# A change to a kernel

A Trainium2 kernel in raw Bass. Each change is traced through the code before it is run; then its result is given, and at the end why.

## The inputs

The reference program's inputs, by name, type and shape:

~~~text
x: float32 [32, 256, 256]
cond_1024: float32 [32, 256]
L0_cond_Wx: float32 [256, 256]
L0_cond_Wh: float32 [256, 256]
L1_cond_W: float32 [256, 256]
L1_cond_V: float32 [256, 256]
L1_cond_alpha: float32 [256]
L2_cond_W_router: float32 [8, 512]
L2_cond_router_bias: float32 [8]
L2_cond_s_w1: float32 [2, 512, 256]
L2_cond_s_w3: float32 [2, 512, 256]
L2_cond_s_w2: float32 [2, 256, 512]
L2_cond_r_w1: float32 [8, 256, 256]
L2_cond_r_w2: float32 [8, 256, 256]
L3_cond_conv_b: float32 [256]
L3_cond_Wp: float32 [256, 128]
L3_cond_bp: float32 [128]
L3_cond_Ws: float32 [256, 64]
L3_cond_bs: float32 [64]
L3_cond_A_log: float32 [64]
L3_cond_dt_log: float32 [64]
L3_cond_Wo: float32 [64, 256]
L3_cond_bo: float32 [256]
~~~

## The kernel

This version passes the check below. Parts that the changes do not touch are left out, as marked.

~~~python
from contextlib import ExitStack
import concourse.bass as bass
from concourse import mybir
ALU = mybir.AluOpType
ACT = mybir.ActivationFunctionType
AX_X = mybir.AxisListType.X
F32 = mybir.dt.float32
F16 = mybir.dt.float16
U32 = mybir.dt.uint32
P = 128
B, T, D = 32, 256, 256
KD = D // P
N_SHARED, FF_SHARED = 2, 512
N_ROUTED, FF_ROUTED = 8, 256
N_STATE = 64
TAPS = B
STEPS = 8
TOK = STEPS * B
CHUNKS = T // STEPS
PAIRS = CHUNKS // 2
PAIR = 2 * TOK
HIST = (TAPS - 1) * B
QB = TOK // P
SHARED_UNITS = N_SHARED * FF_SHARED // (2 * P)
UNITS = SHARED_UNITS + N_ROUTED
BANKS = 4
LAG = 4
CHAIN_AT = 1
W_SCALE = 64.0
H_SCALE = 16.0
Y_SCALE = 1.0 / (W_SCALE * H_SCALE)
LAYER = 4.0
HIDS = 3
SPLITS = 6
GATE_OPS = 22
TAP_OPS = KD * TAPS
POST_OPS = 5
_SMALL = [
# ... lines 39 to 45 left out
SMALL = {}
# ... lines 47 to 50 left out
SMALL_COLS = _at
FIRST_COLS = SMALL["w"][0]
# ... lines 53 to 55 left out
BIG_COLS = RW2 + N_ROUTED * KD * FF_ROUTED
STAGE = 2048
STAGES = BIG_COLS // STAGE
A_LO = 0.8187307530779818
A_HI = 0.9607894391523232
def last_user(m):
    use = lambda j: 2 * j + 1 if j < SHARED_UNITS else SHARED_UNITS + j
    before = use(m) - BANKS
    if before < 0:
        before += 2 * SHARED_UNITS + N_ROUTED
        return (before // 2 if before < 2 * SHARED_UNITS else before - SHARED_UNITS) - UNITS
    return before // 2 if before < 2 * SHARED_UNITS else before - SHARED_UNITS
def taps_at(slot):
    first, n = LAG, 2 * UNITS + 1 - LAG
    at = lambda j: max(0, min(TAP_OPS, TAP_OPS * j // n))
    return range(at(slot - first), at(slot - first + 1))
class Turn:
    def __init__(self, i):
        self.i = i
    def chunk(self, offset):
        return self.i * 2 + offset
    def has(self, offset):
        return not isinstance(self.i, int) or 0 <= 2 * self.i + offset < CHUNKS
    def at(self, i):
        return isinstance(self.i, int) and self.i == i
    def has_pair(self, offset):
        return not isinstance(self.i, int) or 0 <= self.i + offset < PAIRS
FIRST_TURN, LAST_TURN = 3, PAIRS - 1
TURNS = PAIRS + 3
def run_turns(engine, body, first=FIRST_TURN, last=LAST_TURN):
    for i in range(first):
        body(Turn(i))
    with engine.Fori(first, last + 1) as i:
        body(Turn(i))
    for i in range(last + 1, TURNS):
        body(Turn(i))
def wait(engine, sem, value):
    if not isinstance(value, int) or value > 0:
        engine.wait_ge(sem, value)
def build(nc: bass.Bass, x_t: bass.AP, small_w: bass.AP, big_w: bass.AP, out_t: bass.AP, gates_dram: bass.AP):
    with ExitStack() as ctx:
        def sb(name, shape, dt=F32):
            return ctx.enter_context(nc.sbuf_tensor(name, shape, dt))
        def psum(name, shape):
            return ctx.enter_context(nc.psum_tensor(name, shape, F32))
        def sem(name):
            return ctx.enter_context(nc.semaphore(name))
# ... lines 103 to 120 left out
        proj, skip = part("proj", k=KD, n=2 * N_STATE), part("skip", k=KD, n=N_STATE)
        w_out = part("out")
        proj_bias, skip_bias = part("proj_bias"), part("skip_bias")
        out_bias, conv_bias = part("out_bias"), part("conv_bias")
# ... lines 125 to 147 left out
        w_out_dt = sb("w_out_dt", [N_STATE, D])
        x_in = [sb(f"x_in{p}", [P, KD, TOK]) for p in range(2)]
# ... lines 150 to 159 left out
        hid = [sb(f"hid{j}", [P, 2, TOK]) for j in range(HIDS)]
        hid_hi = [sb(f"hid_hi{j}", [P, 2, TOK], F16) for j in range(SPLITS)]
# ... lines 162 to 183 left out
        hist = sb("hist", [P, KD, HIST + PAIR])
        conv = sb("conv", [P, KD, PAIR])
        z_b = sb("z_b", [N_STATE, PAIR])
        c_t = sb("c_t", [N_STATE, PAIR])
        u_t = sb("u_t", [N_STATE, PAIR])
        z_abs = sb("z_abs", [N_STATE, PAIR])
        z_exp = sb("z_exp", [N_STATE, PAIR])
        z_ln = sb("z_ln", [N_STATE, PAIR])
# ... lines 192 to 194 left out
        y_t = sb("y_t", [N_STATE, PAIR])
        out_sb = [sb(f"out_sb{q}", [P, KD, TOK]) for q in range(2)]
# ... lines 197 to 199 left out
        ps_misc = psum("ps_misc", [P, KD, TOK])
# ... lines 201 to 207 left out
        x_loaded = [sem(f"x_loaded{p}") for p in range(2)]
        x_hi_done, x_lo_done = sem("x_hi_done"), sem("x_lo_done")
        rnn_sums, h_ready, h_hi_done, h_lo_done = sem("rnn_sums"), sem("h_ready"), sem("h_hi_done"), sem("h_lo_done")
        x1_done, x1_hi_done, x1_lo_done = sem("x1_done"), sem("x1_hi_done"), sem("x1_lo_done")
        spike_sums, membrane, spiked = sem("spike_sums"), sem("membrane"), sem("spiked")
        x2_done, x2_hi_done, x2_lo_done = sem("x2_done"), sem("x2_hi_done"), sem("x2_lo_done")
        router_sums, gate_ops, scored = sem("router_sums"), sem("gate_ops"), sem("scored")
# ... lines 215 to 217 left out
        evacuated, gated = sem("evacuated"), sem("gated")
        hi_done, lo_done, summed = sem("hi_done"), sem("lo_done"), sem("summed")
        x3_done, hist_half, hist_ready = sem("x3_done"), sem("hist_half"), sem("hist_ready")
        taps_done = sem("taps_done")
        post_sums, post_copied, post_act = sem("post_sums"), sem("post_copied"), sem("post_act")
        post_ops, out_sums, out_done = sem("post_ops"), sem("out_sums"), sem("out_done")
        out_stored = sem("out_stored")
        cols = [slice(s * B, (s + 1) * B) for s in range(STEPS)]
        halves = [slice(q * TOK, (q + 1) * TOK) for q in range(2)]
        PREP_OPS = 19
        block = ctx.enter_context(nc.Block())
        @block.sync
        def _(sp):
            sp.dma_start(small[:, 0:FIRST_COLS], small_w[:, 0:FIRST_COLS]).then_inc(first_loaded, 16)
            for c in range(2):
                sp.dma_start(x_in[c][:], x_t[:, :, c * TOK:(c + 1) * TOK]).then_inc(x_loaded[c], 16)
            sp.dma_start(small[:, FIRST_COLS:], small_w[:, FIRST_COLS:]).then_inc(small_loaded, 16)
            for j in range(STAGES):
                if j >= 2:
                    sp.wait_ge(stage_hi, j - 1)
                    sp.wait_ge(stage_lo, j - 1)
                sp.dma_start(stage[:, j % 2, :], big_w[:, j * STAGE:(j + 1) * STAGE]).then_inc(stage_loaded[j % 2], 16)
            def turn(t):
                for hf in range(2):
                    if t.has(hf - 2):
                        c = t.chunk(hf - 2)
                        sp.wait_ge(gate_ops, GATE_OPS * (c + 1))
                        sp.dma_start(gates_dram[hf].rearrange("(q p) e -> p q e", p=P), gates[hf][:]).then_inc(gates_stored, 16)
                        sp.wait_ge(gates_stored, 16 * (c + 1))
                        if t.at(1) and hf == 0:
                            sp.wait_ge(stage_lo, STAGES)
                        wait(sp, gated, N_ROUTED * (c - 1))
                        sp.dma_start(gates_all[hf], gates_dram[hf].rearrange("(o n) e -> o n e", o=1).broadcast_to((P, TOK, N_ROUTED))).then_inc(gates_loaded[hf], 16)
                    if hf == 0 and t.has_pair(-3):
                        for q in range(2):
                            n = t.chunk(q - 6)
                            sp.wait_ge(out_done, KD * (n + 1))
                            sp.dma_start(out_t[:, :, bass.ds(n * TOK, TOK)], out_sb[q][:]).then_inc(out_stored, 16)
                    if t.has(hf) and t.has(hf + 2):
                        c = t.chunk(hf)
                        sp.wait_ge(x1_done, c + 1)
                        sp.dma_start(x_in[hf][:], x_t[:, :, bass.ds((c + 2) * TOK, TOK)]).then_inc(x_loaded[hf], 16)
            run_turns(sp, turn, last=LAST_TURN - 1)
            sp.wait_ge(out_stored, 16 * CHUNKS)
        @block.tensor
        def _(pe):
            PASSES = ((0, 0), (0, 1), (1, 0))
            def products(out, pairs, first=True):
                last = None
                for j, (w, v) in enumerate(pairs):
                    last = nc.tensor.matmul(out, w, v, start=first and j == 0, stop=j == len(pairs) - 1, skip_group_check=True)
                return last
            def project(ps, out_cols, weights, data, data_cols, first):
                passes = PASSES if len(data) == 2 else ((0, 0), (1, 0))
                for mt in range(KD):
                    last = products(ps[:, mt, out_cols], [
                        (weights[a][:, k, mt * P:(mt + 1) * P], data[b][:, k, data_cols])
                        for k in range(KD) for a, b in passes], first=first and mt == 0)
                return last
            def unit_hidden(c, m, par):
                before = last_user(m)
                if before % UNITS < SHARED_UNITS:
                    wait(pe, evacuated, SHARED_UNITS * (c + before // UNITS) + before % UNITS + 1)
                else:
                    wait(pe, activated, UNITS * c + before + 1)
                split = x2_split[par]
                w = (w_hi, w_lo)
# ... lines 285 to 297 left out
            def unit_output(c, m):
# ... lines 299 to 308 left out
                last.then_inc(summed, 1)
            pe.wait_ge(small_loaded, 16)
            products(ps_misc[:, 0, 0:N_ROUTED], [(cond4[:, k, :], router[:, KD + k, :]) for k in range(KD)]).then_inc(cond_mm, 1)
            pe.wait_ge(rnn_weights, 1)
            every = slice(0, TOK)
            def turn(t):
                for hf in range(2):
                    for m in range(UNITS):
                        s = m - CHAIN_AT
                        if 0 <= s < STEPS and t.has(hf):
                            c = t.chunk(hf)
                            data, at = (cond_split, slice(0, B)) if t.at(0) and hf == 0 and s == 0 else (h_split[hf], cols[s])
                            wait(pe, h_lo_done, STEPS * c + s)
                            project(ps_rnn, cols[s], wh_split, data, at, first=False).then_inc(rnn_sums, 1)
                        if 0 <= s < STEPS and t.has(hf - 1):
                            c = t.chunk(hf - 1)
                            if t.at(0) and s == 0:
                                data, at = cond_split, slice(0, B)
                            else:
                                wait(pe, spiked, STEPS * c + s)
                                data, at = [spikes[1 - hf] if s else spikes[hf]], cols[s - 1]
                            project(ps_spike, cols[s], v_split, data, at, first=False).then_inc(spike_sums, 1)
                        if t.has(hf - 2):
                            c = t.chunk(hf - 2)
                            if m == 0:
                                if t.at(1) and hf == 0:
                                    pe.wait_ge(stage_lo, STAGES)
                                pe.wait_ge(x2_lo_done, c + 1)
                            unit_hidden(c, m, hf)
                        if m >= LAG and t.has(hf - 2):
                            unit_output(t.chunk(hf - 2), m - LAG)
                        if m < LAG and t.has(hf - 3):
                            unit_output(t.chunk(hf - 3), UNITS + m - LAG)
                        if m == 0 and t.has(hf - 2):
                            c = t.chunk(hf - 2)
                            wait(pe, gate_ops, GATE_OPS * (c - 1) + 1)
                            if hf == 1 and t.has_pair(-3):
                                pe.wait_ge(out_done, KD * t.chunk(-4))
                            for q in range(QB):
                                last = products(ps_misc[:, 0, q * N_ROUTED:(q + 1) * N_ROUTED],
                                                [(x2_split[hf][a][:, k, q * P:(q + 1) * P], router_split[b][:, k, :])
                                                 for k in range(KD) for a, b in PASSES], first=q == 0)
                            last.then_inc(router_sums, 1)
                        if m == 0 and t.has(hf):
                            c = t.chunk(hf)
                            pe.wait_ge(x_lo_done, c + 1)
                            wait(pe, h_ready, STEPS * c)
                            project(ps_rnn, every, wx_split, x_split[hf], every, first=True)
                        if m == 0 and t.has(hf - 1):
                            c = t.chunk(hf - 1)
                            if t.at(0):
                                pe.wait_ge(prep, PREP_OPS)
                            pe.wait_ge(x1_lo_done, c + 1)
                            wait(pe, spiked, STEPS * c)
                            project(ps_spike, every, w_spike_split, x1_split[1 - hf], every, first=True)
                        if hf == 0 and t.has_pair(-3):
                            j = t.i - 3
                            if m in (1, 2):
                                q = m - 1
                                if q == 0:
                                    pe.wait_ge(taps_done, TAP_OPS * (j + 1))
                                    if t.has(-2):
                                        pe.wait_ge(gate_ops, GATE_OPS * t.chunk(-2) + 1)
                                    else:
                                        pe.wait_ge(gate_ops, GATE_OPS * CHUNKS)
                                    wait(pe, out_done, KD * 2 * j)
                                else:
                                    pe.wait_ge(post_copied, 3 * (2 * j + 1))
                                products(ps_misc[:, 0, :], [(proj[:, k, :], conv[:, k, halves[q]]) for k in range(KD)])
                                products(ps_misc[0:N_STATE, 1, :], [(skip[:, k, :], hist[:, k, HIST + q * TOK:HIST + (q + 1) * TOK]) for k in range(KD)], first=False).then_inc(post_sums, 1)
                            if m in (8, 10):
                                q = (m - 8) // 2
                                if q == 0:
                                    pe.wait_ge(post_copied, 3 * (2 * j + 2))
                                    pe.wait_ge(post_ops, POST_OPS * (j + 1))
                                else:
                                    pe.wait_ge(out_done, KD * (2 * j + 1))
                                for mt in range(KD):
                                    last = products(ps_misc[:, mt, :], [(w_out_dt[:, mt * P:(mt + 1) * P], y_t[:, halves[q]])], first=mt == 0)
                                last.then_inc(out_sums, 1)
            run_turns(pe, turn)
        @block.scalar
        def _(act):
            nc.scalar.preload_act_table_set("natural_log_exp_and_others")
            act.wait_ge(small_loaded, 16)
            lg = logs[0:N_STATE, :]
            nc.scalar.activation(state_abs[:], lg, ACT.Abs).then_inc(prep_act, 1)
            act.wait_ge(prep_act, 1)
            nc.scalar.activation(state_exp[:], state_abs[:], ACT.Exp, scale=-1.0).then_inc(prep_act, 1)
            act.wait_ge(prep_act, 2)
            nc.scalar.activation(state_ln[:], state_exp[:], ACT.Ln, bias=1.0).then_inc(prep_act, 1)
            nc.scalar.preload_act_table_set("gelu_and_others")
            def weight_stage(j):
                act.wait_ge(stage_loaded[j % 2], 16 * (j // 2 + 1))
                nc.scalar.activation(w_hi[:, j * STAGE:(j + 1) * STAGE], stage[:, j % 2, :], ACT.Copy, scale=W_SCALE).then_inc(stage_hi, 1)
            def turn(t):
                for hf in range(2):
                    for m in range(UNITS):
# ... lines 407 to 409 left out
                        if m == 0 and t.has(hf):
                            act.wait_ge(x_loaded[hf], 16 * (t.i + 1))
                            nc.scalar.activation(x_split[hf][0][:], x_in[hf][:], ACT.Copy).then_inc(x_hi_done, 1)
                        if 0 <= s < STEPS and t.has(hf):
                            c = t.chunk(hf)
                            act.wait_ge(rnn_sums, STEPS * c + s + 1)
                            to, at = (hf, cols[s + 1]) if s < STEPS - 1 else (1 - hf, cols[0])
                            nc.scalar.activation(h_split[to][0][:, :, at], ps_rnn[:, :, cols[s]], ACT.Tanh, scale=1.0 / W_SCALE).then_inc(h_hi_done, 1)
                            if s == STEPS - 1:
                                wait(act, x1_done, c)
                            nc.scalar.activation(h_rnn[to][:, :, at], ps_rnn[:, :, cols[s]], ACT.Tanh, scale=1.0 / W_SCALE).then_inc(h_ready, 1)
                        if m == 0 and t.has(hf - 2):
                            nc.scalar.preload_act_table_set("silu_and_others")
                        if m == SHARED_UNITS and t.has(hf - 2) or hf == 0 and m == SHARED_UNITS and t.has_pair(-3):
                            nc.scalar.preload_act_table_set("gelu_and_others")
                        if t.has(hf - 2):
                            c = t.chunk(hf - 2)
                            if m == 1:
                                act.wait_ge(gate_ops, GATE_OPS * c + 1)
                                nc.scalar.activation(half_scores[:], logits[:], ACT.Tanh, scale=0.5).then_inc(scored, 1)
                            act.wait_ge(hidden, UNITS * c + m + 1)
                            if m < SHARED_UNITS:
                                wait(act, evacuated, SHARED_UNITS * c + m - 1)
                                nc.scalar.activation(act_f[m % 2][:], ps_hid[(2 * m) % BANKS][:], ACT.Silu, scale=1.0 / W_SCALE).then_inc(activated, 1)
                            else:
                                act.wait_ge(lo_done, UNITS * c + m - HIDS + 1)
                                nc.scalar.activation(hid[m % HIDS][:], ps_hid[(SHARED_UNITS + m) % BANKS][:], ACT.Gelu, scale=1.0 / W_SCALE).then_inc(activated, 1)
                        if m >= 1 and t.has(hf - 2) or m == 0 and t.has(hf - 3):
                            c = t.chunk(hf - 2) if m else t.chunk(hf - 3)
                            n = (m - 1) % UNITS
                            if n < SHARED_UNITS:
                                act.wait_ge(evacuated, SHARED_UNITS * c + n + 1)
                            else:
                                act.wait_ge(gated, N_ROUTED * c + n - SHARED_UNITS + 1)
                            wait(act, summed, UNITS * c + n - SPLITS + 1)
                            nc.scalar.activation(hid_hi[n % SPLITS][:], hid[n % HIDS][:], ACT.Copy).then_inc(hi_done, 1)
                        if m == 10 and t.has(hf):
                            c = t.chunk(hf)
                            act.wait_ge(x1_done, c + 1)
                            wait(act, spike_sums, STEPS * (c - 2) + 1)
                            nc.scalar.activation(x1_split[hf][0][:], x1[hf][:], ACT.Copy).then_inc(x1_hi_done, 1)
                        if m == 9 and t.has(hf - 1):
                            c = t.chunk(hf - 1)
                            act.wait_ge(x2_done, c + 1)
                            wait(act, hidden, UNITS * (c - 1))
                            nc.scalar.activation(x2_split[1 - hf][0][:], x2[1 - hf][:], ACT.Copy).then_inc(x2_hi_done, 1)
                        if hf == 0 and t.has_pair(-3):
                            j = t.i - 3
                            if m in (1, 2):
                                q = m - 1
                                act.wait_ge(post_sums, 2 * j + q + 1)
                                if q == 0:
                                    wait(act, post_ops, POST_OPS * j)
                                nc.scalar.activation(z_b[:, halves[q]], ps_misc[0:N_STATE, 0, :], ACT.Identity, bias=proj_bias[0:N_STATE, :]).then_inc(post_copied, 1)
                                nc.scalar.activation(c_t[:, halves[q]], ps_misc[N_STATE:P, 0, :], ACT.Tanh, bias=proj_bias[N_STATE:P, :]).then_inc(post_copied, 1)
                                nc.scalar.activation(u_t[:, halves[q]], ps_misc[0:N_STATE, 1, :], ACT.Identity, bias=skip_bias[0:N_STATE, :]).then_inc(post_copied, 1)
                            if m == 3:
                                act.wait_ge(post_copied, 3 * (2 * j + 2))
                                nc.scalar.activation(z_abs[:], z_b[:], ACT.Abs).then_inc(post_act, 1)
                                nc.scalar.preload_act_table_set("natural_log_exp_and_others")
                                act.wait_ge(post_act, 3 * j + 1)
                                nc.scalar.activation(z_exp[:], z_abs[:], ACT.Exp, scale=-1.0).then_inc(post_act, 1)
                                act.wait_ge(post_act, 3 * j + 2)
                                nc.scalar.activation(z_ln[:], z_exp[:], ACT.Ln, bias=1.0).then_inc(post_act, 1)
            run_turns(act, turn)
        @block.vector
        def _(dve):
            n_prep = [0]
            def prepared(ins):
                n_prep[0] += 1
                ins.then_inc(prep, 1)
                dve.wait_ge(prep, n_prep[0])
            n_rnn = [0]
            def split(halves_, source, scale, count):
                count(nc.vector.tensor_scalar(halves_[0][:], source, scale, None, ALU.mult))
                count(nc.vector.scalar_tensor_tensor(halves_[1][:], source, scale, halves_[0][:], ALU.mult, ALU.subtract))
            def rnn_prepared(ins):
                n_rnn[0] += 1
                ins.then_inc(rnn_prep, 1)
                dve.wait_ge(rnn_prep, n_rnn[0])
# ... lines 490 to 526 left out
            def spike_step(c, s, par):
                dve.wait_ge(spike_sums, STEPS * c + s + 1)
                for kd in range(KD):
                    nc.vector.scalar_tensor_tensor(u_mem[:, kd, :], u_mem[:, kd, :], a_col[:, kd:kd + 1], ps_spike[:, kd, cols[s]], ALU.mult, ALU.add).then_inc(membrane, 1)
                if s == 0:
                    wait(dve, x2_done, c - 1)
                dve.wait_ge(membrane, KD * (STEPS * c + s + 1))
                nc.vector.tensor_scalar(spikes[par][:, :, cols[s]], u_mem[:], W_SCALE, None, ALU.is_gt).then_inc(spiked, 1)
            def unit_evacuate(c, m):
                wait(dve, lo_done, UNITS * c + m - HIDS + 1)
                dve.wait_ge(activated, UNITS * c + m + 1)
                nc.vector.scalar_tensor_tensor(hid[m % HIDS][:], ps_hid[(2 * m + 1) % BANKS][:], H_SCALE / (N_SHARED * LAYER * W_SCALE),
                                               act_f[m % 2][:], ALU.mult, ALU.mult).then_inc(evacuated, 1)
            def gate_steps(c, par):
                done = [1]
                def step(ins):
                    done[0] += 1
                    ins.then_inc(gate_ops, 1)
                def settle():
                    dve.wait_ge(gate_ops, GATE_OPS * c + done[0])
                def hold():
                    nc.vector.memset(dve_hold[:], 0.0)
                dve.wait_ge(scored, c + 1)
                step(nc.vector.tensor_scalar(scores[:], half_scores[:], 0.5, 0.5, ALU.mult, ALU.add))
                settle()
                step(nc.vector.tensor_tensor(select[:], scores[:], router_bias, ALU.add))
                settle()
                hold()
                for q in range(QB):
                    step(nc.vector.max(top[:, q, :], select[:, q, :]))
                settle()
                hold()
                for q in range(QB):
                    step(nc.vector.max_index(top_at[:, q, :], top[:, q, :], select[:, q, :]))
                settle()
                step(nc.vector.tensor_copy(top_at_f[:], top_at[:, :, 0:2]))
                settle()
                for q in range(QB):
                    step(nc.vector.tensor_scalar(chosen0[:, q, :], iota, top_at_f[:, q, 0:1], None, ALU.is_equal))
                settle()
                for q in range(QB):
                    step(nc.vector.scalar_tensor_tensor(chosen[:, q, :], iota, top_at_f[:, q, 1:2], chosen0[:, q, :], ALU.is_equal, ALU.add))
                settle()
                step(nc.vector.tensor_tensor(picked[:], chosen[:], scores[:], ALU.mult))
                settle()
                step(nc.vector.tensor_reduce(denom[:], picked[:], AX_X, ALU.add))
                settle()
                step(nc.vector.tensor_scalar(denom_eps[:], denom[:], 1e-9, None, ALU.add))
                step(nc.vector.tensor_scalar(denom_ok[:], denom[:], 1e-9, None, ALU.is_gt))
                settle()
                unit = H_SCALE / LAYER
                step(nc.vector.reciprocal(denom_inv[:], denom_eps[:]))
                step(nc.vector.tensor_scalar(gate_even[:], denom_ok[:], -0.5 * unit, 0.5 * unit, ALU.mult, ALU.add))
                settle()
                step(nc.vector.scalar_tensor_tensor(gate_scale[:], denom_inv[:], unit, denom_ok[:], ALU.mult, ALU.mult))
                settle()
                for q in range(QB):
                    step(nc.vector.tensor_scalar(gate_a[:, q, :], scores[:, q, :], gate_scale[:, q:q + 1], gate_even[:, q:q + 1], ALU.mult, ALU.add))
                settle()
                wait(dve, gates_stored, 16 * (c - 1))
                step(nc.vector.tensor_tensor(gates[par][:], gate_a[:], chosen[:], ALU.mult))
                assert done[0] == GATE_OPS, done[0]
            def tap(j, n):
                k, kd = n // KD, n % KD
                window = hist[:, kd, k * B:k * B + PAIR]
                if k == 0:
                    if kd == 0:
                        dve.wait_ge(hist_ready, j + 1)
                        wait(dve, post_sums, 2 * j)
                    ins = nc.vector.tensor_scalar(conv[:, kd, :], window, cond[:, kd, 0:1], conv_bias[:, kd:kd + 1], ALU.mult, ALU.add)
                else:
                    dve.wait_ge(taps_done, TAP_OPS * j + n - KD + 1)
                    ins = nc.vector.scalar_tensor_tensor(conv[:, kd, :], window, cond[:, kd, k:k + 1], conv[:, kd, :], ALU.mult, ALU.add)
                ins.then_inc(taps_done, 1)
            def scan(j):
                by_time = lambda ap: ap.rearrange("p (t b) -> p t b", b=B)
                turned = lambda ap: ap[:].rearrange("p b t -> p t b")
                dve.wait_ge(post_act, 3 * (j + 1))
                nc.vector.scalar_tensor_tensor(b_t[:], z_b[:], 0.0, z_ln[:], ALU.max, ALU.add).then_inc(post_ops, 1)
                dve.wait_ge(post_ops, POST_OPS * j + 1)
                nc.vector.tensor_tensor(turned(drive), by_time(b_t[:]), by_time(u_t[:]), ALU.mult).then_inc(post_ops, 1)
                dve.wait_ge(post_ops, POST_OPS * j + 2)
                nc.vector.scalar_tensor_tensor(drive[:, :, 0], state[:, :, 2 * STEPS - 1], decay[:, 0:1], drive[:, :, 0], ALU.mult, ALU.add).then_inc(post_ops, 1)
                dve.wait_ge(post_ops, POST_OPS * j + 3)
                nc.vector.tensor_tensor_scan(state[:].rearrange("p b t -> p (b t)"), decay_run[:].rearrange("p b t -> p (b t)"),
                                             drive[:].rearrange("p b t -> p (b t)"), 0.0, ALU.mult, ALU.add).then_inc(post_ops, 1)
                dve.wait_ge(post_ops, POST_OPS * j + 4)
                wait(dve, out_sums, 2 * j)
                nc.vector.tensor_tensor(by_time(y_t[:]), by_time(c_t[:]), turned(state), ALU.mult).then_inc(post_ops, 1)
            def turn(t):
                for hf in range(2):
                    for m in range(UNITS):
# ... lines 619 to 621 left out
                        if m == 1 and t.has(hf - 2):
                            c = t.chunk(hf - 2)
                            dve.wait_ge(router_sums, c + 1)
                            wait(dve, scored, c)
                            nc.vector.scalar_tensor_tensor(logits[:], ps_misc[:, 0, 0:QB * N_ROUTED].rearrange("p (q e) -> p q e", q=QB), 1.0 / W_SCALE,
                                                           cond_logits[:].rearrange("p (q e) -> p q e", q=1).broadcast_to((P, QB, N_ROUTED)), ALU.mult, ALU.add).then_inc(gate_ops, 1)
                        if m == LAG and t.has(hf - 3):
                            c = t.chunk(hf - 3)
                            dve.wait_ge(summed, UNITS * (c + 1))
                            wait(dve, hist_ready, t.i - 2 + hf)
                            nc.vector.scalar_tensor_tensor(x3_new[:, :, halves[1 - hf]], ps_y[:], Y_SCALE, x2[1 - hf][:], ALU.mult, ALU.add).then_inc(x3_done, 1)
                        if hf == 0 and m == LAG and t.has_pair(-2):
                            j = t.i - 2
                            dve.wait_ge(x3_done, 2 * (j + 1))
                            wait(dve, taps_done, TAP_OPS * j)
                            wait(dve, post_sums, 2 * j)
                            wait(dve, out_done, KD * 2 * (j - 1))
                            at = HIST // 2
                            nc.vector.tensor_copy(hist[:, :, 0:at], hist[:, :, PAIR:PAIR + at]).then_inc(hist_half, 1)
                            dve.wait_ge(hist_half, 2 * j + 1)
                            nc.vector.tensor_copy(hist[:, :, at:HIST], hist[:, :, PAIR + at:PAIR + HIST]).then_inc(hist_half, 1)
                            dve.wait_ge(hist_half, 2 * j + 2)
                            nc.vector.tensor_copy(hist[:, :, HIST:], x3_new[:]).then_inc(hist_ready, 1)
                        if 0 <= s < STEPS and t.has(hf - 1):
                            spike_step(t.chunk(hf - 1), s, 1 - hf)
                        if m < SHARED_UNITS and t.has(hf - 2):
                            unit_evacuate(t.chunk(hf - 2), m)
                        if m == 1 and t.has(hf - 2):
                            gate_steps(t.chunk(hf - 2), hf)
                        todo = [(t.i - 2, n) for n in taps_at(UNITS * hf + m)] if t.has_pair(-2) else []
                        if t.has_pair(-3):
                            todo = [(t.i - 3, n) for n in taps_at(UNITS * hf + m + 2 * UNITS)] + todo
                        for j, n in todo[:len(todo) // 2]:
                            tap(j, n)
                        if m >= 1 and t.has(hf - 2) or m == 0 and t.has(hf - 3):
                            c = t.chunk(hf - 2) if m else t.chunk(hf - 3)
                            n = (m - 1) % UNITS
                            dve.wait_ge(hi_done, UNITS * c + n + 1)
                            nc.vector.tensor_tensor(hid_lo[n % SPLITS][:], hid[n % HIDS][:], hid_hi[n % SPLITS][:], ALU.subtract).then_inc(lo_done, 1)
                        for j, n in todo[len(todo) // 2:]:
                            tap(j, n)
                        if hf == 0 and t.has_pair(-3):
                            j = t.i - 3
                            if m == 5:
                                scan(j)
                            if m in (9, 11):
                                q = (m - 9) // 2
                                dve.wait_ge(out_sums, 2 * j + q + 1)
                                wait(dve, out_stored, 16 * (2 * j))
                                shifted = HIST
                                if t.has_pair(-2):
                                    dve.wait_ge(hist_ready, j + 2)
                                    shifted = HIST - PAIR
                                for kd in range(KD):
                                    nc.vector.scalar_tensor_tensor(out_sb[q][:, kd, :], ps_misc[:, kd, :], out_bias[:, kd:kd + 1],
                                                                   hist[:, kd, shifted + q * TOK:shifted + (q + 1) * TOK], ALU.add, ALU.add).then_inc(out_done, 1)
            dve.wait_ge(pool_start, 1)
            run_turns(dve, turn)
        @block.gpsimd
        def _(pool):
            nc.gpsimd.memset(hist[:], 0.0).then_inc(pool_start, 1)
            pool.wait_ge(pool_start, 1)
            pool.wait_ge(h_start, 1)
            def turn(t):
                for hf in range(2):
                    for m in range(UNITS):
                        s = m - CHAIN_AT
                        if m == 0 and t.has(hf):
                            pool.wait_ge(x_hi_done, t.chunk(hf) + 1)
                            nc.gpsimd.tensor_tensor(x_split[hf][1][:], x_in[hf][:], x_split[hf][0][:], ALU.subtract).then_inc(x_lo_done, 1)
                        if 0 <= s < STEPS and t.has(hf):
                            to, at = (hf, cols[s + 1]) if s < STEPS - 1 else (1 - hf, cols[0])
                            pool.wait_ge(h_ready, STEPS * t.chunk(hf) + s + 1)
                            nc.gpsimd.tensor_tensor(h_split[to][1][:, :, at], h_rnn[to][:, :, at], h_split[to][0][:, :, at], ALU.subtract).then_inc(h_lo_done, 1)
                        if m >= SHARED_UNITS and t.has(hf - 2):
                            c = t.chunk(hf - 2)
                            e = m - SHARED_UNITS
                            if e == 0:
                                pool.wait_ge(gates_loaded[hf], 16 * t.i)
                            pool.wait_ge(activated, UNITS * c + m + 1)
                            gate = gates_all[hf][:, :, e:e + 1].rearrange("p n o -> p o n").broadcast_to((P, 2, TOK))
                            nc.gpsimd.tensor_tensor(hid[m % HIDS][:], hid[m % HIDS][:], gate, ALU.mult).then_inc(gated, 1)
                        if m == 8 and t.has(hf):
                            c = t.chunk(hf)
                            pool.wait_ge(h_ready, STEPS * c + STEPS - 1)
                            pool.wait_ge(x_loaded[hf], 16 * (t.i + 1))
                            wait(pool, x2_done, c - 1)
                            nc.gpsimd.tensor_tensor(x1[hf][:], x_in[hf][:], h_rnn[hf][:], ALU.add).then_inc(x1_done, 1)
                        if m == 9 and t.has(hf - 1):
                            c = t.chunk(hf - 1)
                            pool.wait_ge(spiked, STEPS * (c + 1))
                            wait(pool, x3_done, c - 1)
                            nc.gpsimd.tensor_tensor(x2[1 - hf][:], x1[1 - hf][:], spikes[1 - hf][:], ALU.add).then_inc(x2_done, 1)
                        if m == 10 and t.has(hf - 1):
                            c = t.chunk(hf - 1)
                            pool.wait_ge(x2_hi_done, c + 1)
                            nc.gpsimd.tensor_tensor(x2_split[1 - hf][1][:], x2[1 - hf][:], x2_split[1 - hf][0][:], ALU.subtract).then_inc(x2_lo_done, 1)
                        if m == 11 and t.has(hf):
                            pool.wait_ge(x1_hi_done, t.chunk(hf) + 1)
                            nc.gpsimd.tensor_tensor(x1_split[hf][1][:], x1[hf][:], x1_split[hf][0][:], ALU.subtract).then_inc(x1_lo_done, 1)
            run_turns(pool, turn)
def kernel(**inputs):
# ... lines 724 to 727 left out
    def rows(w):
        n = w.shape[1]
        return w.reshape(-1, P, n).transpose(1, 0, 2).reshape(P, -1)
    def lay(v, width):
        full = np.zeros((P, width), np.float32)
        full[:v.shape[0], :v.shape[1]] = v
        return full
# ... lines 735 to 738 left out
    parts = {
# ... lines 740 to 743 left out
        "cond4": rows(np.tile(c.T, (1, P // B))), "router": rows(a["L2_cond_W_router"].T),
        "router_bias": everywhere(np.tile(a["L2_cond_router_bias"], QB)),
# ... lines 746 to 758 left out
    args = [nc.dram_tensor(n, v.shape, F32, kind="ExternalInput").ap() for n, v in arrays.items()]
    args.append(nc.dram_tensor("out_t", (P, KD, T * B), F32, kind="ExternalOutput").ap())
    args.append(nc.dram_tensor("gates_scratch", (2, TOK, N_ROUTED), F32, kind="Internal").ap())
# ... lines 762 to 766 left out
~~~

## The check

Each version is built for the chip and then run in the instruction-level simulator with its race detector on. The run must end, and the outputs must be finite and agree with the reference within bounds. A version can fail by a data race, a semaphore race, a deadlock, NaN or inf, wrong values, a read of memory that it has not written, or a refusal by the build. The simulator fills memory that was never written with NaN and refuses most reads of bytes that still belong to an earlier tile.

## Change 1, to the kernel above

~~~diff
--- before.py
+++ after.py
@@ -65,10 +65,13 @@
         before += 2 * SHARED_UNITS + N_ROUTED
         return (before // 2 if before < 2 * SHARED_UNITS else before - SHARED_UNITS) - UNITS
     return before // 2 if before < 2 * SHARED_UNITS else before - SHARED_UNITS
+_TAPS = [0, 0, 0, 0, 0, 0, 3, 3, 3, 3, 3, 3,
+         5, 2, 1, 4, 2, 2, 3, 2, 3, 3, 3, 3,
+         5, 2, 4, 2]
+assert sum(_TAPS) == TAP_OPS and len(_TAPS) <= 2 * UNITS + LAG
 def taps_at(slot):
-    first, n = LAG, 2 * UNITS + 1 - LAG
-    at = lambda j: max(0, min(TAP_OPS, TAP_OPS * j // n))
-    return range(at(slot - first), at(slot - first + 1))
+    done = sum(_TAPS[:slot])
+    return range(done, done + (_TAPS[slot] if slot < len(_TAPS) else 0))
 class Turn:
     def __init__(self, i):
         self.i = i
@@ -248,15 +251,15 @@
                             sp.wait_ge(stage_lo, STAGES)
                         wait(sp, gated, N_ROUTED * (c - 1))
                         sp.dma_start(gates_all[hf], gates_dram[hf].rearrange("(o n) e -> o n e", o=1).broadcast_to((P, TOK, N_ROUTED))).then_inc(gates_loaded[hf], 16)
-                    if hf == 0 and t.has_pair(-3):
+                    if t.has(hf) and t.has(hf + 2):
+                        c = t.chunk(hf)
+                        sp.wait_ge(x1_done, c + 1)
+                        sp.dma_start(x_in[hf][:], x_t[:, :, bass.ds((c + 2) * TOK, TOK)]).then_inc(x_loaded[hf], 16)
+                    if hf == 1 and t.has_pair(-3):
                         for q in range(2):
                             n = t.chunk(q - 6)
                             sp.wait_ge(out_done, KD * (n + 1))
                             sp.dma_start(out_t[:, :, bass.ds(n * TOK, TOK)], out_sb[q][:]).then_inc(out_stored, 16)
-                    if t.has(hf) and t.has(hf + 2):
-                        c = t.chunk(hf)
-                        sp.wait_ge(x1_done, c + 1)
-                        sp.dma_start(x_in[hf][:], x_t[:, :, bass.ds((c + 2) * TOK, TOK)]).then_inc(x_loaded[hf], 16)
             run_turns(sp, turn, last=LAST_TURN - 1)
             sp.wait_ge(out_stored, 16 * CHUNKS)
         @block.tensor
@@ -343,7 +346,9 @@
                             c = t.chunk(hf - 2)
                             wait(pe, gate_ops, GATE_OPS * (c - 1) + 1)
                             if hf == 1 and t.has_pair(-3):
-                                pe.wait_ge(out_done, KD * t.chunk(-4))
+                                pe.wait_ge(post_copied, 3 * t.chunk(-4))
+                            if hf == 0 and t.has_pair(-4):
+                                pe.wait_ge(out_done, KD * t.chunk(-6))
                             for q in range(QB):
                                 last = products(ps_misc[:, 0, q * N_ROUTED:(q + 1) * N_ROUTED],
                                                 [(x2_split[hf][a][:, k, q * P:(q + 1) * P], router_split[b][:, k, :])
@@ -361,31 +366,32 @@
                             pe.wait_ge(x1_lo_done, c + 1)
                             wait(pe, spiked, STEPS * c)
                             project(ps_spike, every, w_spike_split, x1_split[1 - hf], every, first=True)
-                        if hf == 0 and t.has_pair(-3):
-                            j = t.i - 3
-                            if m in (1, 2):
-                                q = m - 1
-                                if q == 0:
-                                    pe.wait_ge(taps_done, TAP_OPS * (j + 1))
-                                    if t.has(-2):
-                                        pe.wait_ge(gate_ops, GATE_OPS * t.chunk(-2) + 1)
-                                    else:
-                                        pe.wait_ge(gate_ops, GATE_OPS * CHUNKS)
-                                    wait(pe, out_done, KD * 2 * j)
-                                else:
-                                    pe.wait_ge(post_copied, 3 * (2 * j + 1))
-                                products(ps_misc[:, 0, :], [(proj[:, k, :], conv[:, k, halves[q]]) for k in range(KD)])
-                                products(ps_misc[0:N_STATE, 1, :], [(skip[:, k, :], hist[:, k, HIST + q * TOK:HIST + (q + 1) * TOK]) for k in range(KD)], first=False).then_inc(post_sums, 1)
-                            if m in (8, 10):
-                                q = (m - 8) // 2
-                                if q == 0:
-                                    pe.wait_ge(post_copied, 3 * (2 * j + 2))
-                                    pe.wait_ge(post_ops, POST_OPS * (j + 1))
-                                else:
-                                    pe.wait_ge(out_done, KD * (2 * j + 1))
-                                for mt in range(KD):
-                                    last = products(ps_misc[:, mt, :], [(w_out_dt[:, mt * P:(mt + 1) * P], y_t[:, halves[q]])], first=mt == 0)
-                                last.then_inc(out_sums, 1)
+                        if hf == 0 and m in (4, 5) and t.has_pair(-3):
+                            j, q = t.i - 3, m - 4
+                            if q == 0:
+                                pe.wait_ge(taps_done, TAP_OPS * (j + 1))
+                                pe.wait_ge(gate_ops, GATE_OPS * t.chunk(-2) + 1 if t.has(-2) else GATE_OPS * CHUNKS)
+                                wait(pe, out_done, KD * 2 * j)
+                            else:
+                                pe.wait_ge(post_copied, 3 * (2 * j + 1))
+                            at = HIST
+                            if t.has_pair(-2):
+                                pe.wait_ge(hist_ready, j + 2)
+                                at = HIST - PAIR
+                            products(ps_misc[:, 0, :], [(proj[:, k, :], conv[:, k, halves[q]]) for k in range(KD)])
+                            products(ps_misc[0:N_STATE, 1, :], [(skip[:, k, :], hist[:, k, at + q * TOK:at + (q + 1) * TOK]) for k in range(KD)], first=False).then_inc(post_sums, 1)
+                        if hf == 1 and m in (4, 6) and t.has_pair(-3):
+                            j, q = t.i - 3, (m - 4) // 2
+                            if q == 0:
+                                pe.wait_ge(post_copied, 3 * (2 * j + 2))
+                                if t.has(-1):
+                                    pe.wait_ge(gate_ops, GATE_OPS * t.chunk(-1) + 1)
+                                pe.wait_ge(post_ops, POST_OPS * (j + 1))
+                            else:
+                                pe.wait_ge(out_done, KD * (2 * j + 1))
+                            for mt in range(KD):
+                                last = products(ps_misc[:, mt, :], [(w_out_dt[:, mt * P:(mt + 1) * P], y_t[:, halves[q]])], first=mt == 0)
+                            last.then_inc(out_sums, 1)
             run_turns(pe, turn)
         @block.scalar
         def _(act):
@@ -418,9 +424,37 @@
                             if s == STEPS - 1:
                                 wait(act, x1_done, c)
                             nc.scalar.activation(h_rnn[to][:, :, at], ps_rnn[:, :, cols[s]], ACT.Tanh, scale=1.0 / W_SCALE).then_inc(h_ready, 1)
+                        if m >= 1 and t.has(hf - 2) or m == 0 and t.has(hf - 3):
+                            c = t.chunk(hf - 2) if m else t.chunk(hf - 3)
+                            n = (m - 1) % UNITS
+                            if n < SHARED_UNITS:
+                                act.wait_ge(evacuated, SHARED_UNITS * c + n + 1)
+                            else:
+                                act.wait_ge(gated, N_ROUTED * c + n - SHARED_UNITS + 1)
+                            wait(act, summed, UNITS * c + n - SPLITS + 1)
+                            nc.scalar.activation(hid_hi[n % SPLITS][:], hid[n % HIDS][:], ACT.Copy).then_inc(hi_done, 1)
+                        if hf == 0 and m in (5, 6) and t.has_pair(-3):
+                            j, q = t.i - 3, m - 5
+                            act.wait_ge(post_sums, 2 * j + q + 1)
+                            if q == 0:
+                                wait(act, post_ops, POST_OPS * j)
+                            nc.scalar.activation(z_b[:, halves[q]], ps_misc[0:N_STATE, 0, :], ACT.Identity, bias=proj_bias[0:N_STATE, :]).then_inc(post_copied, 1)
+                            nc.scalar.activation(c_t[:, halves[q]], ps_misc[N_STATE:P, 0, :], ACT.Tanh, bias=proj_bias[N_STATE:P, :]).then_inc(post_copied, 1)
+                            nc.scalar.activation(u_t[:, halves[q]], ps_misc[0:N_STATE, 1, :], ACT.Identity, bias=skip_bias[0:N_STATE, :]).then_inc(post_copied, 1)
+                        if hf == 1 and m == 0 and t.has_pair(-3):
+                            j = t.i - 3
+                            act.wait_ge(post_copied, 3 * (2 * j + 2))
+                            nc.scalar.activation(z_abs[:], z_b[:], ACT.Abs).then_inc(post_act, 1)
+                            nc.scalar.preload_act_table_set("natural_log_exp_and_others")
+                            act.wait_ge(post_act, 3 * j + 1)
+                            nc.scalar.activation(z_exp[:], z_abs[:], ACT.Exp, scale=-1.0).then_inc(post_act, 1)
+                            act.wait_ge(post_act, 3 * j + 2)
+                            nc.scalar.activation(z_ln[:], z_exp[:], ACT.Ln, bias=1.0).then_inc(post_act, 1)
+                            if not t.has(hf - 2):
+                                nc.scalar.preload_act_table_set("gelu_and_others")
                         if m == 0 and t.has(hf - 2):
                             nc.scalar.preload_act_table_set("silu_and_others")
-                        if m == SHARED_UNITS and t.has(hf - 2) or hf == 0 and m == SHARED_UNITS and t.has_pair(-3):
+                        if m == SHARED_UNITS and t.has(hf - 2):
                             nc.scalar.preload_act_table_set("gelu_and_others")
                         if t.has(hf - 2):
                             c = t.chunk(hf - 2)
@@ -434,15 +468,6 @@
                             else:
                                 act.wait_ge(lo_done, UNITS * c + m - HIDS + 1)
                                 nc.scalar.activation(hid[m % HIDS][:], ps_hid[(SHARED_UNITS + m) % BANKS][:], ACT.Gelu, scale=1.0 / W_SCALE).then_inc(activated, 1)
-                        if m >= 1 and t.has(hf - 2) or m == 0 and t.has(hf - 3):
-                            c = t.chunk(hf - 2) if m else t.chunk(hf - 3)
-                            n = (m - 1) % UNITS
-                            if n < SHARED_UNITS:
-                                act.wait_ge(evacuated, SHARED_UNITS * c + n + 1)
-                            else:
-                                act.wait_ge(gated, N_ROUTED * c + n - SHARED_UNITS + 1)
-                            wait(act, summed, UNITS * c + n - SPLITS + 1)
-                            nc.scalar.activation(hid_hi[n % SPLITS][:], hid[n % HIDS][:], ACT.Copy).then_inc(hi_done, 1)
                         if m == 10 and t.has(hf):
                             c = t.chunk(hf)
                             act.wait_ge(x1_done, c + 1)
@@ -453,24 +478,6 @@
                             act.wait_ge(x2_done, c + 1)
                             wait(act, hidden, UNITS * (c - 1))
                             nc.scalar.activation(x2_split[1 - hf][0][:], x2[1 - hf][:], ACT.Copy).then_inc(x2_hi_done, 1)
-                        if hf == 0 and t.has_pair(-3):
-                            j = t.i - 3
-                            if m in (1, 2):
-                                q = m - 1
-                                act.wait_ge(post_sums, 2 * j + q + 1)
-                                if q == 0:
-                                    wait(act, post_ops, POST_OPS * j)
-                                nc.scalar.activation(z_b[:, halves[q]], ps_misc[0:N_STATE, 0, :], ACT.Identity, bias=proj_bias[0:N_STATE, :]).then_inc(post_copied, 1)
-                                nc.scalar.activation(c_t[:, halves[q]], ps_misc[N_STATE:P, 0, :], ACT.Tanh, bias=proj_bias[N_STATE:P, :]).then_inc(post_copied, 1)
-                                nc.scalar.activation(u_t[:, halves[q]], ps_misc[0:N_STATE, 1, :], ACT.Identity, bias=skip_bias[0:N_STATE, :]).then_inc(post_copied, 1)
-                            if m == 3:
-                                act.wait_ge(post_copied, 3 * (2 * j + 2))
-                                nc.scalar.activation(z_abs[:], z_b[:], ACT.Abs).then_inc(post_act, 1)
-                                nc.scalar.preload_act_table_set("natural_log_exp_and_others")
-                                act.wait_ge(post_act, 3 * j + 1)
-                                nc.scalar.activation(z_exp[:], z_abs[:], ACT.Exp, scale=-1.0).then_inc(post_act, 1)
-                                act.wait_ge(post_act, 3 * j + 2)
-                                nc.scalar.activation(z_ln[:], z_exp[:], ACT.Ln, bias=1.0).then_inc(post_act, 1)
             run_turns(act, turn)
         @block.vector
         def _(dve):
@@ -634,7 +641,7 @@
                             j = t.i - 2
                             dve.wait_ge(x3_done, 2 * (j + 1))
                             wait(dve, taps_done, TAP_OPS * j)
-                            wait(dve, post_sums, 2 * j)
+                            wait(dve, post_sums, 2 * (j - 1))
                             wait(dve, out_done, KD * 2 * (j - 1))
                             at = HIST // 2
                             nc.vector.tensor_copy(hist[:, :, 0:at], hist[:, :, PAIR:PAIR + at]).then_inc(hist_half, 1)
@@ -644,37 +651,35 @@
                             nc.vector.tensor_copy(hist[:, :, HIST:], x3_new[:]).then_inc(hist_ready, 1)
                         if 0 <= s < STEPS and t.has(hf - 1):
                             spike_step(t.chunk(hf - 1), s, 1 - hf)
-                        if m < SHARED_UNITS and t.has(hf - 2):
-                            unit_evacuate(t.chunk(hf - 2), m)
-                        if m == 1 and t.has(hf - 2):
-                            gate_steps(t.chunk(hf - 2), hf)
                         todo = [(t.i - 2, n) for n in taps_at(UNITS * hf + m)] if t.has_pair(-2) else []
                         if t.has_pair(-3):
                             todo = [(t.i - 3, n) for n in taps_at(UNITS * hf + m + 2 * UNITS)] + todo
-                        for j, n in todo[:len(todo) // 2]:
+                        for j, n in todo[:1]:
                             tap(j, n)
                         if m >= 1 and t.has(hf - 2) or m == 0 and t.has(hf - 3):
                             c = t.chunk(hf - 2) if m else t.chunk(hf - 3)
                             n = (m - 1) % UNITS
                             dve.wait_ge(hi_done, UNITS * c + n + 1)
                             nc.vector.tensor_tensor(hid_lo[n % SPLITS][:], hid[n % HIDS][:], hid_hi[n % SPLITS][:], ALU.subtract).then_inc(lo_done, 1)
-                        for j, n in todo[len(todo) // 2:]:
+                        for j, n in todo[1:]:
                             tap(j, n)
-                        if hf == 0 and t.has_pair(-3):
-                            j = t.i - 3
-                            if m == 5:
-                                scan(j)
-                            if m in (9, 11):
-                                q = (m - 9) // 2
-                                dve.wait_ge(out_sums, 2 * j + q + 1)
-                                wait(dve, out_stored, 16 * (2 * j))
-                                shifted = HIST
-                                if t.has_pair(-2):
-                                    dve.wait_ge(hist_ready, j + 2)
-                                    shifted = HIST - PAIR
-                                for kd in range(KD):
-                                    nc.vector.scalar_tensor_tensor(out_sb[q][:, kd, :], ps_misc[:, kd, :], out_bias[:, kd:kd + 1],
-                                                                   hist[:, kd, shifted + q * TOK:shifted + (q + 1) * TOK], ALU.add, ALU.add).then_inc(out_done, 1)
+                        if m < SHARED_UNITS and t.has(hf - 2):
+                            unit_evacuate(t.chunk(hf - 2), m)
+                        if m == 1 and t.has(hf - 2):
+                            gate_steps(t.chunk(hf - 2), hf)
+                        if hf == 1 and m == 2 and t.has_pair(-3):
+                            scan(t.i - 3)
+                        if hf == 1 and m in (5, 7) and t.has_pair(-3):
+                            j, q = t.i - 3, (m - 5) // 2
+                            dve.wait_ge(out_sums, 2 * j + q + 1)
+                            wait(dve, out_stored, 16 * (2 * j))
+                            at = HIST
+                            if t.has_pair(-2):
+                                dve.wait_ge(hist_ready, j + 2)
+                                at = HIST - PAIR
+                            for kd in range(KD):
+                                nc.vector.scalar_tensor_tensor(out_sb[q][:, kd, :], ps_misc[:, kd, :], out_bias[:, kd:kd + 1],
+                                                               hist[:, kd, at + q * TOK:at + (q + 1) * TOK], ALU.add, ALU.add).then_inc(out_done, 1)
             dve.wait_ge(pool_start, 1)
             run_turns(dve, turn)
         @block.gpsimd
~~~

### Trace

1. Hunks in order.
- `_TAPS`/`taps_at`: placement of the 64 taps per pair (`conv`, `hist`, `taps_done`).
- SP: output stores move from hf 0 to hf 1, after the `x_in` load.
- PE router: hf 1 waits on `post_copied`; hf 0 gains an `out_done` wait (`ps_misc`).
- PE post: projections at hf 0 m 4, 5 read `hist` shifted; output products at hf 1 m 4, 6.
- ACT: `hid_hi` copy moves before activation m; post copies at m 5, 6; Exp/Ln chain at hf 1 m 0; table preloads change.
- DVE: the shift waits for `post_sums` of one pair earlier; evacuate and gate steps follow `hid_lo`; scan at hf 1 m 2, outputs at hf 1 m 5, 7.

2. Constants: SHARED_UNITS = 4, UNITS = 12, TAP_OPS = 64, HIST = 992, PAIR = 512, CHUNKS = 32, PAIRS = 16, turns 0 to 18. `_TAPS` sums to 18 + 33 + 13 = 64 over 28 entries, and 2*12 + 4 = 28, so the assert holds. Slots 0..23 run in turn j+2 and 24..27 in turn j+3 at m 0..3. Pair i-2 has zero taps in slots 0..5, so pair i-3 finishes first. The first tap, slot 6, follows the shift at m 4. The tap two back is covered by `TAP_OPS * j + n - KD + 1`.

3. Does the early shift destroy what the skip product needs? Turn i, j = i-3. The shift moves columns 992..1503 to 480..991, and 480 = HIST - PAIR. PE waits `hist_ready, j + 2`, exactly the copy for pair i-2, and then reads at 480. The source and destination of each half copy do not overlap (0..495 from 512..1007, 496..991 from 1008..1503), and the third copy waits for `hist_half` 2j+2. Turn 18 has no shift and reads at 992. Turn 17 shifts pair 15 and reads pair 14 at 480. All consistent.

4. Is the weaker `wait(dve, post_sums, 2 * (j - 1))` enough? In turn i it asks for 2(i-3), the sums of pair i-4, the last PE reader of old `hist`. DVE's own output reads are covered by `out_done` 4(i-3). For `conv`, tap 0 of pair i-2 in slot 6 still waits for 2(i-2), both posts of pair i-3. In turn 3 these are 0 for the shift and 2 for the tap; in turn 17, 28 and 30. Closed.

5. `ps_misc` is 2*256*4 = 2048 bytes, one bank with several users; the Trainium skill's PSUM page makes any two engines in one bank and quadrant at once an error, so the handovers back to PE are listed for turn i.
- Router hf 0, after the outputs of pair i-4: `out_done` KD*(2i-6); pair i-4 ends at 2*KD*(i-3), equal. Turn 3 asks 0.
- Logits read, then post q 0: `gate_ops` 22*(2i-2)+1, plus `out_done` KD*2*j.
- Post q 1 after the q 0 copies: 3(2j+1).
- Router hf 1 after the q 1 copies: 3*(2i-4) = 3(2j+2), equal.
- Output q 0 after the hf 1 logits: `gate_ops` 22*(2i-1)+1 when `t.has(-1)`. Turns 17 and 18 have no router, and the wait on `post_copied` remains.
- Output q 1: `out_done` KD*(2j+1).
Turn 18 post waits 22*32 and `out_done` KD*30. No handover is open. The skip product with `first=False` still follows a 128-partition `start` in that bank, whose clear covers all four quadrants.

6. Can PE hf 0 m 4 block its own provider? `hist_ready` j+2 needs `x3_done` 2(i-1), which needs `summed` 12*(2i-2), whose last unit output is at PE m 3. DVE reaches m 4 after its tail taps at m 3, evacuation 3 included. PE's m 4 recurrent and spike products precede the post, so ACT and DVE are fed. No loop.

7. PE m 5 waits `post_copied` 3(2j+1), from ACT m 5. Before it, ACT needs `rnn_sums` for s = 4 (issued earlier in PE m 5), `gated` for unit 4 and `post_sums` 2j+1 (PE m 4). Unit 4's gating needs `activated` of unit 4 and `gates_loaded`, from SP after DVE's m 1 gate steps. ACT m 6 needs `post_sums` 2j+2 from PE m 5. DVE's m 6 tap waits for the same. Progress holds.

8. Does the earlier `hid_hi` copy deadlock? At ACT m 1 it waits `evacuated` 4c+1, from DVE m 0, which waits `activated` of unit 0. DVE m 1 writes logits first, then waits `hi_done` 12c+1 (ACT, before the scores), then evacuates 1 on `activated` 12c+2, then gates on `scored`. ACT order is copy, `scored`, activation, matching that. At m 0, the copy of unit 11 needs Pool m 11, whose chain (x2 at 9, its low half at 10) rests on ACT m 9 work. `summed` for n-6 is from three PE slots earlier. Acyclic.

9. Buffer reuse after the swap: evacuation m writes `hid[m % 3]` after `lo_done` 12c+m-2, hence after `hid_lo` of m-3, which itself followed `hi_done`. `act_f` is guarded by `evacuated` 4c+m-1. `hid_hi` and `hid_lo` keep the `summed` guard.

10. Post chain: ACT hf 1 m 0 needs `post_copied` 3(2j+2) from its own m 6; scan at DVE hf 1 m 2 needs `post_act` 3(j+1); PE hf 1 m 4 needs `post_ops` 5(j+1); DVE m 5, PE m 6 and DVE m 7 alternate by `out_sums` and `out_done`. `z_b`, `c_t`, `u_t`, `z_ln` are rewritten only after `post_ops` 5j. `y_t` is guarded by `out_sums` 2j.

11. Tables: post Tanh at hf 0 m 5, 6 follows the gelu preload at m 4. The kernel already runs recurrent Tanh in that set; Identity, Copy and Abs are in every set by the skill's ScalarE page. After Ln, silu is loaded when `t.has(hf - 2)`, otherwise gelu, so turns 17 and 18 find Tanh. The Fori begins and ends with gelu.

12. SP: hf 1 handles gates first, then `x_in` (`x1_done`, Pool hf 1 m 8), then outputs (`out_done`, DVE m 7). None of those providers needs this turn's store; DVE's `out_stored` 32j counts every store of earlier pairs. The next turn's gates are needed only at Pool m 4.

13. Left out: `unit_output`'s waits, part of `unit_hidden` and DVE lines 619 to 621. The printed orders around them leave `summed`, `x3_done` and PE positions of those calls unchanged.

14. Weighing: no fault appears in order, count or bank. The riskiest new access is the skip product on shifted `hist`, closed by `pe.wait_ge(hist_ready, j + 2)` before it and by the next shift's `post_sums` wait. A pass is forecast, with the remaining risk in unseen lines.

Verdict before the run: it passes the check (chance of passing: 88 in 100).

### Result

The version passed the check.

## Why change 1 passed

A near version deadlocked:

~~~text
DeadlockException: Deadlock detected!
simulate(): machine quiescent with 24 timeline(s) still parked — deadlock:
  Core 0: PE waits for DVE, DVE waits for PE.
  The program has branches, so an instruction said to be still to come may never run.
  Core 0: PE is stuck at I-3199 (Matmult, kernel.py:271): hist_ready (Sem145) is 1 and must be >= 2. DVE I-7240 (TensorCopy, kernel.py:651) would add 1, but comes 5 instructions after I-7230, where DVE is stuck; 2 more instructions would add to it.
  Core 0: DVE is stuck at I-7230 (RegisterAlu, just before kernel.py:647): post_sums (Sem147) is 0 and must be >= 2. PE I-3202 (Matmult, kernel.py:271) would add 1, b
~~~

From that version to this one:

~~~diff
--- before.py
+++ after.py
@@ -642,5 +642,5 @@
                             dve.wait_ge(x3_done, 2 * (j + 1))
                             wait(dve, taps_done, TAP_OPS * j)
-                            wait(dve, post_sums, 2 * j)
+                            wait(dve, post_sums, 2 * (j - 1))
                             wait(dve, out_done, KD * 2 * (j - 1))
                             at = HIST // 2
~~~

The easiest place to break was the new two-way dependence between PE and DVE around `hist`. PE's moved skip product now runs `pe.wait_ge(hist_ready, j + 2)` and reads from `HIST - PAIR`, so it needs the shift of the same turn. DVE's shift must therefore not wait for that post.

The near version kept `wait(dve, post_sums, 2 * j)`. In turn 3 DVE's j is 1 and PE's j is 0. DVE wanted `post_sums` 2, which only pair 0's two posts supply, while PE's first post wanted `hist_ready` 2, which only this shift supplies. The message names both: `hist_ready` is 1 and must be >= 2 at I-3199, and `post_sums` is 0 and must be >= 2 at I-7230, five instructions before I-7240.

With `wait(dve, post_sums, 2 * (j - 1))` turn 3 asks 0. In general it asks 2(i-3), the posts through pair i-4, so the last PE reader of the columns about to be overwritten is still covered. Pair i-3's input moves to columns 480 to 991, where PE reads it. `conv` keeps its own guard, `wait(dve, post_sums, 2 * j)` in `tap`.

The rule, from the code and the message: a producer may not wait for the consumer that needs its result.

The trace in hindsight. The forecast was right. Steps 3, 4 and 6 decided it: the shifted read, the weaker wait (0 in turn 3, 28 in turn 17) and the absence of a loop. Step 6 lists only the `x3_done` side of what the shift needs and does not name the shift's own `post_sums` wait. Step 4 gives its value but asks only whether it is strong enough, not whether the old 2 * j would close a cycle; the near run shows that it would. Step 13 rests on left-out lines. The pass settles, in the simulator, the open doubt about `unit_output`, `unit_hidden` and the hidden DVE lines. The chip is not run.

To carry over. When a consumer is moved to read a buffer after its producer's next shift and gains a wait on that shift, recompute at the first looped turn every wait in front of the shift. It must cover the last readers of the old bytes and must not include the moved consumer.
